# A change to a kernel

A Trainium2 kernel in Tile. Each change is traced through the code before it is run; then its result is given, and at the end why.

## The inputs

From the reference program:

~~~python
kernel_name = 'mk_adj_ffn_d1_adj_256_0109b4'
~~~

The reference program's inputs, by name, type and shape:

~~~text
x: float32 [32, 512, 256]
adj: int32 [512, 512]
L0_gnn_mlp1_w: float32 [256, 512]
L0_gnn_mlp1_b: float32 [512]
L0_gnn_mlp2_w: float32 [512, 256]
L0_gnn_mlp2_b: float32 [256]
L0_gnn_W_fc: float32 [512, 512]
L0_gnn_a_fc: float32 [1024, 1]
L0_gnn_W_hand: float32 [256, 256]
L0_gnn_a_hand: float32 [512, 1]
L0_ffn_W_fx: float32 [256, 512]
L0_ffn_b_fx: float32 [512]
L0_ffn_W_x: float32 [256, 512]
L0_ffn_b_x: float32 [512]
L0_ffn_W_slice: float32 [64, 64]
L0_ffn_b_slice: float32 [64]
L0_ffn_W_q: float32 [64, 64]
L0_ffn_W_k: float32 [64, 64]
L0_ffn_W_v: float32 [64, 64]
L0_ffn_W_out: float32 [512, 256]
L0_ffn_b_out: float32 [256]
L0_ffn_temperature: float32 [1, 8, 1, 1]
~~~

## The kernel

This version passes the check below.

~~~python
from contextlib import ExitStack
import concourse.bass as bass
import concourse.tile as tile
from concourse import mybir
from concourse.masks import make_identity
from concourse._compat import with_exitstack
F32 = mybir.dt.float32
I32 = mybir.dt.int32
AF = mybir.ActivationFunctionType
OP = mybir.AluOpType
AX = mybir.AxisListType
P = 128
ALPHA = 0.2
MASKED = -4.5e16
@with_exitstack
def adj_ffn_kernel(
    ctx: ExitStack,
    tc: tile.TileContext,
    x,
    adj,
    mlp1_w,
    mlp1_b,
    mlp2_w,
    mlp2_b,
    W_fc,
    a_fc,
    W_hand,
    a_hand,
    W_fx,
    b_fx,
    W_x,
    b_x,
    W_slice,
    b_slice,
    W_q,
    W_k,
    W_v,
    W_out,
    b_out,
    temperature,
    out,
):
    nc = tc.nc
    B, N, D = x.shape
    HID = mlp1_w.shape[1]
    NT = N // P
    KD = D // P
    KH = HID // P
    HEADS = temperature.shape[1]
    G = W_slice.shape[1]
    C = W_slice.shape[0]
    INNER = HEADS * C
    NP = INNER // P
    assert G == C == 64 and HEADS * G == 512 and N == 512 and HID == 512 and D == 256
    const = ctx.enter_context(tc.tile_pool(name="const", bufs=1))
    psum = ctx.enter_context(tc.tile_pool(name="psum", bufs=2, space=bass.MemoryType.PSUM))
    def ts(i, n=P):
        return slice(i * n, (i + 1) * n)
    def mm_tile(shape):
        return psum.tile(shape, F32, tag="mm", name="mm", bufs=4)
    def tr_tile(shape):
        return psum.tile(shape, F32, tag="tr", name="tr", bufs=2)
    def sm_tile(shape):
        return psum.tile(shape, F32, tag="sm", name="sm", bufs=2)
    def bcast_dram(ap, n):
        return bass.AP(tensor=ap.tensor, offset=ap.offset, ap=[[0, P], [1, n]])
    xin = ctx.enter_context(tc.tile_pool(name="xin", bufs=3))
    xt = {}
    def load_x(b):
        if b < B:
            xt[b] = xin.tile([P, NT, D], F32, name="xt")
            nc.sync.dma_start(xt[b], x[b].rearrange("(t p) d -> p t d", p=P))
    load_x(0)
    w1 = const.tile([P, KD, HID], F32, name="w1")
    nc.sync.dma_start(w1, mlp1_w.rearrange("(k p) f -> p k f", p=P))
    b1 = const.tile([P, KH], F32, name="b1")
    nc.scalar.dma_start(b1, mlp1_b.rearrange("(m p) -> p m", p=P))
    wfc = const.tile([P, KH, HID], F32, name="wfc")
    nc.scalar.dma_start(wfc, W_fc.rearrange("(k p) f -> p k f", p=P))
    w2 = const.tile([P, KH, D], F32, name="w2")
    nc.sync.dma_start(w2, mlp2_w.rearrange("(k p) f -> p k f", p=P))
    b2 = const.tile([P, KD], F32, name="b2")
    nc.scalar.dma_start(b2, mlp2_b.rearrange("(m p) -> p m", p=P))
    wh = const.tile([P, KD, D], F32, name="wh")
    nc.sync.dma_start(wh, W_hand.rearrange("(k p) f -> p k f", p=P))
    wfx = const.tile([P, KD, INNER], F32, name="wfx")
    nc.scalar.dma_start(wfx, W_fx.rearrange("(k p) f -> p k f", p=P))
    bfx = const.tile([1, INNER], F32, name="bfx")
    nc.scalar.dma_start(bfx, b_fx[None, :])
    bout = const.tile([P, D], F32, name="bout")
    nc.sync.dma_start(bout, bcast_dram(b_out, D))
    ident = const.tile([P, P], F32, name="ident")
    make_identity(nc, ident)
    ones = const.tile([P, 1], F32, name="ones")
    nc.vector.memset(ones, 1.0)
    neg1 = const.tile([P, 1], F32, name="neg1")
    nc.vector.memset(neg1, -1.0)
    mhalf = const.tile([P, NT], F32, name="mhalf")
    nc.vector.memset(mhalf, -0.5)
    def block_diag(name, src):
        t = const.tile([P, P], F32, name=name)
        nc.vector.memset(t, 0.0)
        for s in range(2):
            nc.sync.dma_start(t[ts(s, C), ts(s, C)], src)
        return t
    wq2 = block_diag("wq2", W_q)
    wk2 = block_diag("wk2", W_k)
    tokbd = const.tile([P, NP, P], F32, name="tokbd")
    nc.gpsimd.memset(tokbd, 0.0)
    attbd = const.tile([P, NP, P], F32, name="attbd")
    nc.gpsimd.memset(attbd, 0.0)
    wa1 = const.tile([P, KH, 2], F32, name="wa1")
    wa2 = const.tile([P, KD, 2], F32, name="wa2")
    mbias = const.tile([P, NT, N], F32, name="mbias")
    weff = const.tile([P, KD, INNER], F32, name="weff")
    beff = const.tile([P, INNER], F32, name="beff")
    wvo = const.tile([P, NP, D], F32, name="wvo")
    with tc.tile_pool(name="setup", bufs=1) as sp:
        for w, a, wa, kk, width in ((wfc, a_fc, wa1, KH, HID), (wh, a_hand, wa2, KD, D)):
            ab = sp.tile([P, 2, HID], F32, tag="ab", name="ab", bufs=2)
            nc.sync.dma_start(
                ab[:, :, :width],
                bass.AP(tensor=a.tensor, offset=a.offset, ap=[[0, P], [width, 2], [1, width]]),
            )
            for k in range(kk):
                for s in range(2):
                    scr = sp.tile([P, HID], F32, tag="scr", name="scr", bufs=2)
                    nc.vector.scalar_tensor_tensor(
                        scr[:, :width], w[:, k, :], 1.0, ab[:, s, :width],
                        op0=OP.mult, op1=OP.mult, accum_out=wa[:, k, s : s + 1],
                    )
        adjt = sp.tile([P, NT, N], I32, name="adjt")
        nc.sync.dma_start(adjt, adj.rearrange("(t p) j -> p t j", p=P))
        for t in range(NT):
            nc.vector.tensor_scalar(mbias[:, t, :], adjt[:, t, :], 0.0, None, op0=OP.is_gt)
            nc.vector.tensor_scalar(
                mbias[:, t, :], mbias[:, t, :], -1.0, -MASKED, op0=OP.add, op1=OP.mult
            )
        temp = sp.tile([P, HEADS], F32, name="temp")
        nc.sync.dma_start(temp, bcast_dram(temperature, HEADS))
        nc.vector.tensor_scalar(temp, temp, 0.1, 5.0, op0=OP.max, op1=OP.min)
        rtemp = sp.tile([P, HEADS], F32, name="rtemp")
        nc.vector.reciprocal(rtemp, temp)
        rtemp_b = rtemp[:, :, None].to_broadcast([P, HEADS, G])
        ws2 = sp.tile([P, P], F32, name="ws2")
        nc.vector.memset(ws2, 0.0)
        for s in range(2):
            nc.sync.dma_start(ws2[ts(s, C), ts(s, G)], W_slice)
        wx = sp.tile([P, KD, INNER], F32, name="wx")
        nc.sync.dma_start(wx, W_x.rearrange("(k p) f -> p k f", p=P))
        bxc = sp.tile([P, NP], F32, name="bxc")
        nc.scalar.dma_start(bxc, b_x.rearrange("(m p) -> p m", p=P))
        bsl = sp.tile([P, G], F32, name="bsl")
        nc.scalar.dma_start(bsl, bcast_dram(b_slice, G))
        for k in range(KD):
            pt = tr_tile([P, INNER])
            for p in range(NP):
                nc.tensor.transpose(pt[:, ts(p)], wx[:, k, ts(p)], ident)
            wxT = sp.tile([P, INNER], F32, tag="wxT", name="wxT", bufs=2)
            nc.scalar.copy(wxT, pt)
            pw = mm_tile([P, INNER])
            for p in range(NP):
                nc.tensor.matmul(pw[:, ts(p)], wxT[:, ts(p)], ws2, start=True, stop=True)
            nc.vector.tensor_tensor(
                weff[:, k, :].rearrange("p (h g) -> p h g", g=G),
                pw.rearrange("p (h g) -> p h g", g=G), rtemp_b, op=OP.mult,
            )
        pb = mm_tile([P, INNER])
        for p in range(NP):
            bxb = sp.tile([P, P], F32, tag="bxb", name="bxb", bufs=2)
            nc.vector.tensor_copy(bxb, bxc[:, p : p + 1].to_broadcast([P, P]))
            nc.tensor.matmul(pb[:, ts(p)], bxb, ws2, start=True, stop=True)
        beff3 = beff.rearrange("p (h g) -> p h g", g=G)
        nc.vector.tensor_tensor(
            beff3, pb.rearrange("p (h g) -> p h g", g=G),
            bsl[:, None, :].to_broadcast([P, HEADS, G]), op=OP.add,
        )
        nc.vector.tensor_tensor(beff3, beff3, rtemp_b, op=OP.mult)
        wv2 = sp.tile([P, P], F32, name="wv2")
        nc.vector.memset(wv2, 0.0)
        for s in range(2):
            nc.sync.dma_start(wv2[ts(s, C), ts(s, C)], W_v)
        wo = sp.tile([P, NP, D], F32, name="wo")
        nc.scalar.dma_start(wo, W_out.rearrange("(k p) f -> p k f", p=P))
        pt = tr_tile([P, P])
        nc.tensor.transpose(pt, wv2, ident)
        wv2T = sp.tile([P, P], F32, name="wv2T")
        nc.scalar.copy(wv2T, pt)
        for p in range(NP):
            pv = mm_tile([P, D])
            nc.tensor.matmul(pv, wv2T, wo[:, p, :], start=True, stop=True)
            nc.vector.tensor_copy(wvo[:, p, :], pv)
    work = ctx.enter_context(tc.tile_pool(name="work", bufs=1))
    small = ctx.enter_context(tc.tile_pool(name="small", bufs=3))
    def big(name):
        return work.tile([P, 4, 512], F32, tag="big", name=name, bufs=6)
    def med(name, shape=(P, 4, 256)):
        return work.tile(list(shape), F32, tag="med", name=name, bufs=8)
    def layernorm(src, dst):
        st = small.tile([P, NT, nc.vector.BN_STATS_DIM], F32, name="st")
        mv = small.tile([P, NT, nc.vector.BN_AGGR_DIM], F32, name="mv")
        for t in range(NT):
            nc.vector.bn_stats(st[:, t, :], src[:, t, :])
        for t in range(NT):
            nc.vector.bn_aggr(mv[:, t, :], st[:, t, :])
        rstd = small.tile([P, NT], F32, name="rstd")
        nc.gpsimd.tensor_scalar(rstd, mv[:, :, 1], 1e-5, None, op0=OP.add)
        nc.gpsimd.tensor_tensor(rstd, rstd, mhalf, op=OP.pow)
        for t in range(NT):
            nc.vector.tensor_scalar(
                dst[:, t, :D], src[:, t, :], mv[:, t, 0:1], rstd[:, t : t + 1],
                op0=OP.subtract, op1=OP.mult,
            )
    def transpose_features(src, dst):
        for k in range(KD):
            pt = tr_tile([P, N])
            for t in range(NT):
                nc.tensor.transpose(pt[:, ts(t)], src[:, t, ts(k)], ident)
            if k % 2:
                nc.vector.tensor_copy(dst[:, k, :], pt)
            else:
                nc.scalar.copy(dst[:, k, :], pt)
    def logit_columns(srcT, wa, kk):
        pf = sm_tile([P, NT, 2])
        for t in range(NT):
            for k in range(kk):
                nc.tensor.matmul(
                    pf[:, t, :], srcT[:, k, ts(t)], wa[:, k, :], start=(k == 0), stop=(k == kk - 1)
                )
        f = small.tile([P, NT, 2], F32, name="f")
        nc.vector.tensor_copy(f, pf)
        return f
    def elu_elu(t, m):
        nc.vector.tensor_scalar(m, t, 0.0, None, op0=OP.min)
        nc.scalar.activation(m, m, AF.Exp)
        nc.scalar.activation(m, m, AF.Exp, bias=neg1)
        nc.vector.scalar_tensor_tensor(t, m, -1.0, t, op0=OP.add, op1=OP.max)
    o1Ts = {}
    def front(b):
        load_x(b + 1)
        xn = med("xn")
        layernorm(xt[b], xn)
        yield
        xnT = med("xnT", (P, KD, N))
        transpose_features(xn, xnT)
        yield
        o0T = work.tile([P, KH, N], F32, name="o0T", bufs=1)
        for m in range(KH):
            pm = mm_tile([P, N])
            for k in range(KD):
                nc.tensor.matmul(
                    pm, w1[:, k, ts(m)], xnT[:, k, :], start=(k == 0), stop=(k == KD - 1)
                )
            nc.scalar.activation(o0T[:, m, :], pm, AF.Relu, bias=b1[:, m : m + 1])
            yield
        f = logit_columns(o0T, wa1, KH)
        h = big("h")
        for t in range(NT):
            pm = mm_tile([P, HID])
            for k in range(KH):
                nc.tensor.matmul(
                    pm, o0T[:, k, ts(t)], wfc[:, k, :], start=(k == 0), stop=(k == KH - 1)
                )
            if t % 2:
                nc.vector.tensor_copy(h[:, t, :], pm)
            else:
                nc.scalar.copy(h[:, t, :], pm)
            if t == 0:
                fm = small.tile([P, 1], F32, name="fm")
                nc.vector.tensor_reduce(fm, f[:, :, 1], axis=AX.X, op=OP.max)
            if t == 1:
                pf = sm_tile([P, P])
                nc.tensor.transpose(pf, fm.to_broadcast([P, P]), ident)
                f2m = small.tile([P, 1], F32, name="f2m")
                nc.vector.tensor_reduce(f2m, pf, axis=AX.X, op=OP.max)
                ex = small.tile([P, 4, NT], F32, name="ex")
                beta = 1.0 - ALPHA
                sc = small.tile([P, NT], F32, name="sc")
                nc.vector.tensor_scalar(sc, f[:, :, 0], f2m, None, op0=OP.add)
                nc.vector.tensor_scalar(ex[:, 0], sc, beta, 0.0, op0=OP.mult, op1=OP.min)
                nc.vector.tensor_scalar(ex[:, 1], sc, -beta, 0.0, op0=OP.mult, op1=OP.min)
                nc.vector.tensor_scalar(ex[:, 2], f[:, :, 1], f2m, None, op0=OP.subtract)
                nc.vector.tensor_scalar(
                    ex[:, 3], f[:, :, 1], f2m, ALPHA, op0=OP.subtract, op1=OP.mult
                )
                nc.scalar.activation(ex, ex, AF.Exp)
            if t == 3:
                acb = work.tile([P, 2, N], F32, name="acb", bufs=1)
                for s in range(2):
                    pt = tr_tile([P, N])
                    for i in range(NT):
                        nc.tensor.transpose(
                            pt[:, ts(i)], ex[:, s, i : i + 1].to_broadcast([P, P]), ident
                        )
                    nc.scalar.copy(acb[:, s, :], pt)
            yield
        pT = big("pT")
        for j in range(NT):
            nc.vector.tensor_scalar(
                pT[:, j, :], acb[:, 1, :], ex[:, 3, j : j + 1], None, op0=OP.mult
            )
            nc.vector.scalar_tensor_tensor(
                pT[:, j, :], acb[:, 0, :], ex[:, 2, j : j + 1], pT[:, j, :],
                op0=OP.mult, op1=OP.max,
            )
        yield
        o1T = big("o1T")
        o1Ts[b] = o1T
        pd = sm_tile([P, NT])
        late = []
        def finish(i, u):
            pt = tr_tile([P, KH, P])
            for m in range(KH):
                nc.tensor.transpose(pt[:, m, :], u[:, ts(m)], ident)
            nc.vector.tensor_tensor(o1T[:, :, ts(i)], pt, o0T[:, :, ts(i)], op=OP.add)
        for i in range(NT):
            for j in range(NT):
                nc.tensor.matmul(
                    pd[:, i : i + 1], pT[:, j, ts(i)], ones, start=(j == 0), stop=(j == NT - 1)
                )
        rd = small.tile([P, NT], F32, name="rd")
        nc.vector.reciprocal(rd, pd)
        for i in range(NT):
            pm = mm_tile([P, HID])
            for j in range(NT):
                nc.tensor.matmul(
                    pm, pT[:, j, ts(i)], h[:, j, :], start=(j == 0), stop=(j == NT - 1)
                )
            u = work.tile([P, HID], F32, name="u", bufs=2)
            m = work.tile([P, HID], F32, name="m", bufs=2)
            nc.vector.tensor_scalar(u, pm, rd[:, i : i + 1], None, op0=OP.mult)
            elu_elu(u, m)
            late.append((i, u))
            yield
            if i:
                finish(*late.pop(0))
        yield
        finish(*late.pop(0))
        yield
    def back(b):
        o1T = o1Ts.pop(b)
        o2T = med("o2T", (P, KD, N))
        for m in range(KD):
            pm = mm_tile([P, N])
            for k in range(KH):
                nc.tensor.matmul(
                    pm, w2[:, k, ts(m)], o1T[:, k, :], start=(k == 0), stop=(k == KH - 1)
                )
            nc.scalar.activation(o2T[:, m, :], pm, AF.Relu, bias=b2[:, m : m + 1])
            yield
        f = logit_columns(o2T, wa2, KD)
        h = med("h2")
        for t2 in range(NT // 2):
            pm = mm_tile([P, 2, D])
            for s in range(2):
                for k in range(KD):
                    nc.tensor.matmul(
                        pm[:, s, :], o2T[:, k, ts(2 * t2 + s)], wh[:, k, :],
                        start=(k == 0), stop=(k == KD - 1),
                    )
            nc.vector.tensor_copy(h[:, ts(t2, 2), :], pm)
        f2b = work.tile([P, N], F32, name="f2b", bufs=1)
        pt = tr_tile([P, N])
        for j in range(NT):
            nc.tensor.transpose(pt[:, ts(j)], f[:, j, 1:2].to_broadcast([P, P]), ident)
        nc.scalar.copy(f2b, pt)
        yield
        r2 = med("r2")
        for t2 in range(NT // 2):
            pt = tr_tile([P, 2, D])
            for s in range(2):
                for k in range(KD):
                    nc.tensor.transpose(pt[:, s, ts(k)], o2T[:, k, ts(2 * t2 + s)], ident)
            nc.scalar.copy(r2[:, ts(t2, 2), :], pt)
        yield
        pT = big("p2T")
        den = small.tile([P, NT], F32, name="den")
        nmax = small.tile([P, NT], F32, name="nmax")
        late = []
        def turn(i, e):
            pt = tr_tile([P, NT, P])
            for j in range(NT):
                nc.tensor.transpose(pt[:, j, :], e[:, ts(j)], ident)
            if i % 2:
                nc.vector.tensor_copy(pT[:, :, ts(i)], pt)
            else:
                nc.scalar.copy(pT[:, :, ts(i)], pt)
        for i in range(NT):
            e = work.tile([P, N], F32, name="e", bufs=2)
            nc.vector.scalar_tensor_tensor(
                e, f2b, f[:, i, 0:1], mbias[:, i, :], op0=OP.add, op1=OP.add
            )
            nc.vector.scalar_tensor_tensor(e, e, ALPHA, e, op0=OP.mult, op1=OP.max)
            nc.vector.tensor_reduce(
                nmax[:, i : i + 1], e, axis=AX.X, op=OP.max, negate=True
            )
            nc.scalar.activation(
                e, e, AF.Exp, bias=nmax[:, i : i + 1], accum_out=den[:, i : i + 1]
            )
            late.append((i, e))
            yield
            if i:
                turn(*late.pop(0))
        yield
        turn(*late.pop(0))
        rd = small.tile([P, NT], F32, name="rd2")
        nc.vector.reciprocal(rd, den)
        yield
        x1 = work.tile([P, NT, D], F32, name="x1", bufs=1)
        for i2 in range(NT // 2):
            pm = mm_tile([P, 2, D])
            for s in range(2):
                i = 2 * i2 + s
                for j in range(NT):
                    nc.tensor.matmul(
                        pm[:, s, :], pT[:, j, ts(i)], h[:, j, :], start=(j == 0), stop=(j == NT - 1)
                    )
            u = work.tile([P, 2, D], F32, name="u", bufs=2)
            m = work.tile([P, 2, D], F32, name="m", bufs=2)
            for s in range(2):
                i = 2 * i2 + s
                nc.scalar.activation(u[:, s, :], pm[:, s, :], AF.Copy, scale=rd[:, i : i + 1])
            elu_elu(u, m)
            nc.vector.tensor_tensor(u, u, r2[:, ts(i2, 2), :], op=OP.add)
            nc.vector.scalar_tensor_tensor(
                x1[:, ts(i2, 2), :], u, 0.0, xt[b][:, ts(i2, 2), :], op0=OP.max, op1=OP.add
            )
            yield
        xn = work.tile([P, NT, D + 1], F32, name="xn2", bufs=1)
        nc.gpsimd.memset(xn[:, :, D : D + 1], 1.0)
        layernorm(x1, xn)
        nc.gpsimd.tensor_tensor(
            x1, x1, bout[:, None, :].to_broadcast([P, NT, D]), op=OP.add
        )
        yield
        xnT = med("xn2T", (P, KD, N))
        transpose_features(xn, xnT)
        yield
        w = big("w")
        wT = big("wT")
        late = []
        def turn_w(t):
            pt = tr_tile([P, NP, P])
            for p in range(NP):
                nc.tensor.transpose(pt[:, p, :], w[:, t, ts(p)], ident)
            nc.scalar.copy(wT[:, :, ts(t)], pt)
        for t in range(NT):
            pm = mm_tile([P, INNER])
            for k in range(KD):
                nc.tensor.matmul(
                    pm, xnT[:, k, ts(t)], weff[:, k, :], start=(k == 0), stop=(k == KD - 1)
                )
            wt = w[:, t, :]
            w3 = wt.rearrange("p (h g) -> p h g", g=G)
            nc.vector.tensor_tensor(wt, pm, beff, op=OP.add)
            mx = small.tile([P, HEADS], F32, name="mx")
            nc.vector.tensor_reduce(mx, w3, axis=AX.X, op=OP.max)
            nc.vector.tensor_tensor(
                w3, w3, mx[:, :, None].to_broadcast([P, HEADS, G]), op=OP.subtract
            )
            nc.scalar.activation(wt, wt, AF.Exp)
            rs = small.tile([P, HEADS], F32, name="rs")
            nc.vector.tensor_reduce(rs, w3, axis=AX.X, op=OP.add)
            nc.vector.reciprocal(rs, rs)
            nc.gpsimd.tensor_tensor(
                w3, w3, rs[:, :, None].to_broadcast([P, HEADS, G]), op=OP.mult
            )
            late.append(t)
            yield
            if t:
                turn_w(late.pop(0))
        yield
        turn_w(late.pop(0))
        yield
        s1 = work.tile([P, NP, D + 1], F32, name="s1", bufs=1)
        for p in range(NP):
            pm = mm_tile([P, D + 1])
            for t in range(NT):
                nc.tensor.matmul(
                    pm, w[:, t, ts(p)], xn[:, t, :], start=(t == 0), stop=(t == NT - 1)
                )
            rn = small.tile([P, 1], F32, name="rn")
            nc.vector.tensor_scalar(rn, pm[:, D : D + 1], 1e-5, None, op0=OP.add)
            nc.vector.reciprocal(rn, rn)
            nc.vector.tensor_scalar(s1[:, p, :], pm, rn, None, op0=OP.mult)
            yield
        s1T = med("s1T", (P, KD, INNER))
        for k in range(KD):
            pt = tr_tile([P, INNER])
            for p in range(NP):
                nc.tensor.transpose(pt[:, ts(p)], s1[:, p, ts(k)], ident)
            nc.scalar.copy(s1T[:, k, :], pt)
        pn = sm_tile([1, INNER])
        for p in range(NP):
            nc.tensor.matmul(pn[:, ts(p)], s1[:, p, D : D + 1], ident, start=True, stop=True)
        nrow = work.tile([1, INNER], F32, name="nrow", bufs=1)
        nc.scalar.copy(nrow, pn)
        yield
        pm = mm_tile([P, NP, P])
        for p in range(NP):
            for k in range(KD):
                nc.tensor.matmul(
                    pm[:, p, :], wfx[:, k, ts(p)], s1T[:, k, ts(p)], start=(k == 0), stop=False
                )
            nc.tensor.matmul(
                pm[:, p, :], bfx[:, ts(p)], nrow[:, ts(p)], start=False, stop=True
            )
        for s in range(2):
            nc.vector.tensor_copy(tokbd[ts(s, C), :, ts(s, G)], pm[ts(s, C), :, ts(s, G)])
        yield
        qbd = work.tile([P, NP, P], F32, name="qbd", bufs=1)
        ks = work.tile([P, NP, G], F32, name="ks", bufs=1)
        pq = mm_tile([P, NP, P])
        nc.tensor.matmul(pq, wq2, tokbd, start=True, stop=True)
        nc.scalar.copy(qbd, pq)
        pk = mm_tile([P, NP, P])
        nc.tensor.matmul(pk, wk2, tokbd, start=True, stop=True)
        for s in range(2):
            nc.vector.tensor_copy(ks[ts(s, C), :, :], pk[ts(s, C), :, ts(s, G)])
        yield
        vo = med("vo")
        for p2 in range(NP // 2):
            pv = mm_tile([P, 2, D])
            for s in range(2):
                p = 2 * p2 + s
                nc.tensor.matmul(pv[:, s, :], tokbd[:, p, :], wvo[:, p, :], start=True, stop=True)
            nc.scalar.copy(vo[:, ts(p2, 2), :], pv)
        psc = sm_tile([P, NP, G])
        for p in range(NP):
            nc.tensor.matmul(psc[:, p, :], qbd[:, p, :], ks[:, p, :], start=True, stop=True)
        amax = small.tile([P, NP], F32, name="amax")
        nc.vector.tensor_reduce(amax, psc, axis=AX.X, op=OP.max)
        sc = work.tile([P, NP, G], F32, name="sc", bufs=1)
        nc.vector.tensor_tensor(
            sc, psc, amax[:, :, None].to_broadcast([P, NP, G]), op=OP.subtract
        )
        for s in range(2):
            nc.scalar.activation(
                attbd[ts(s, G), :, ts(s, G)], sc[ts(s, G), :, :], AF.Exp, scale=C ** -0.5
            )
        ra = small.tile([P, NP], F32, name="ra")
        nc.vector.tensor_reduce(ra, attbd, axis=AX.X, op=OP.add)
        nc.vector.reciprocal(ra, ra)
        yield
        pt = tr_tile([P, NP, P])
        for p in range(NP):
            nc.tensor.transpose(pt[:, p, :], attbd[:, p, :], ident)
        attT = work.tile([P, NP, P], F32, name="attT", bufs=1)
        nc.vector.tensor_copy(attT, pt)
        yield
        gg = med("gg")
        for p2 in range(NP // 2):
            pg = mm_tile([P, 2, D])
            for s in range(2):
                p = 2 * p2 + s
                nc.tensor.matmul(pg[:, s, :], attT[:, p, :], vo[:, p, :], start=True, stop=True)
            for s in range(2):
                p = 2 * p2 + s
                nc.scalar.activation(
                    gg[:, p, :], pg[:, s, :], AF.Copy, scale=ra[:, p : p + 1]
                )
        yield
        y = work.tile([P, NT, D], F32, name="y", bufs=2)
        for t2 in range(NT // 2):
            po = mm_tile([P, 2, D])
            for s in range(2):
                t = 2 * t2 + s
                for p in range(NP):
                    nc.tensor.matmul(
                        po[:, s, :], wT[:, p, ts(t)], gg[:, p, :], start=(p == 0), stop=(p == NP - 1)
                    )
            nc.vector.tensor_tensor(y[:, ts(t2, 2), :], po, x1[:, ts(t2, 2), :], op=OP.add)
            yield
        nc.sync.dma_start(out[b].rearrange("(t p) d -> p t d", p=P), y)
    for b in range(B + 1):
        running = []
        if b:
            running.append(back(b - 1))
        if b < B:
            running.append(front(b))
        while running:
            running = [g for g in running if next(g, running) is not running]
_INS = [
    "x",
    "adj",
    "L0_gnn_mlp1_w",
    "L0_gnn_mlp1_b",
    "L0_gnn_mlp2_w",
    "L0_gnn_mlp2_b",
    "L0_gnn_W_fc",
    "L0_gnn_a_fc",
    "L0_gnn_W_hand",
    "L0_gnn_a_hand",
    "L0_ffn_W_fx",
    "L0_ffn_b_fx",
    "L0_ffn_W_x",
    "L0_ffn_b_x",
    "L0_ffn_W_slice",
    "L0_ffn_b_slice",
    "L0_ffn_W_q",
    "L0_ffn_W_k",
    "L0_ffn_W_v",
    "L0_ffn_W_out",
    "L0_ffn_b_out",
    "L0_ffn_temperature",
]
_OUTS = [((32, 512, 256), "float32")]
def kernel(**inputs):
    import numpy as _np
    import concourse.bacc as _bacc
    import concourse.tile as _tile
    from concourse import mybir as _mybir
    from concourse.bass_utils import run_bass_kernel_spmd as _run
    nc = _bacc.Bacc("TRN2", target_bir_lowering=False, num_devices=1)
    arrays, args = {}, []
    for name in _INS:
        a = _np.ascontiguousarray(inputs[name])
        arrays[f"in_{name}_dram"] = a
        args.append(
            nc.dram_tensor(
                f"in_{name}_dram", a.shape, _mybir.dt.from_np(a.dtype), kind="ExternalInput"
            ).ap()
        )
    for i, (shape, dtype) in enumerate(_OUTS):
        dt = _mybir.dt.from_np(_np.dtype(dtype))
        args.append(nc.dram_tensor(f"out_{i}_dram", shape, dt, kind="ExternalOutput").ap())
    with _tile.TileContext(nc) as tc:
        adj_ffn_kernel(tc, *args)
    r = _run(nc, [arrays], core_ids=[0])
    got = tuple(r.results[0][f"out_{i}_dram"] for i in range(len(_OUTS)))
    return got[0]
~~~

## The check

Each version is built for the chip and then run in the instruction-level simulator with its race detector on. The run must end, and the outputs must be finite and agree with the reference within bounds. A version can fail by a data race, a semaphore race, a deadlock, NaN or inf, wrong values, a read of memory that it has not written, or a refusal by the build. The simulator fills memory that was never written with NaN and refuses most reads of bytes that still belong to an earlier tile. Tile gives a tile its slot at its first write; tiles of one tag take their slots in the order in which the code first writes them, while other ready work may be reordered; a deadlock over slots is found when the kernel is built.

## Change 1, to the kernel above

~~~diff
--- before.py
+++ after.py
@@ -57,11 +57,11 @@
     def ts(i, n=P):
         return slice(i * n, (i + 1) * n)
     def mm_tile(shape):
-        return psum.tile(shape, F32, tag="mm", name="mm", bufs=4)
+        return psum.tile(shape, F32, tag="mm", name="mm", bufs=5)
     def tr_tile(shape):
         return psum.tile(shape, F32, tag="tr", name="tr", bufs=2)
     def sm_tile(shape):
-        return psum.tile(shape, F32, tag="sm", name="sm", bufs=2)
+        return psum.tile(shape, F32, tag="sm", name="sm", bufs=1)
     def bcast_dram(ap, n):
         return bass.AP(tensor=ap.tensor, offset=ap.offset, ap=[[0, P], [1, n]])
     xin = ctx.enter_context(tc.tile_pool(name="xin", bufs=3))
@@ -75,18 +75,22 @@
     nc.sync.dma_start(w1, mlp1_w.rearrange("(k p) f -> p k f", p=P))
     b1 = const.tile([P, KH], F32, name="b1")
     nc.scalar.dma_start(b1, mlp1_b.rearrange("(m p) -> p m", p=P))
-    wfc = const.tile([P, KH, HID], F32, name="wfc")
-    nc.scalar.dma_start(wfc, W_fc.rearrange("(k p) f -> p k f", p=P))
+    HH = HID // 2
+    wfc = const.tile([P, KH, 2, HH + 1], F32, name="wfc")
+    for s in range(2):
+        nc.scalar.dma_start(
+            wfc[:, :, s, :HH], W_fc[:, ts(s, HH)].rearrange("(k p) f -> p k f", p=P)
+        )
     w2 = const.tile([P, KH, D], F32, name="w2")
     nc.sync.dma_start(w2, mlp2_w.rearrange("(k p) f -> p k f", p=P))
     b2 = const.tile([P, KD], F32, name="b2")
     nc.scalar.dma_start(b2, mlp2_b.rearrange("(m p) -> p m", p=P))
-    wh = const.tile([P, KD, D], F32, name="wh")
-    nc.sync.dma_start(wh, W_hand.rearrange("(k p) f -> p k f", p=P))
+    wh = const.tile([P, KD, D + 2], F32, name="wh")
+    nc.sync.dma_start(wh[:, :, :D], W_hand.rearrange("(k p) f -> p k f", p=P))
     wfx = const.tile([P, KD, INNER], F32, name="wfx")
     nc.scalar.dma_start(wfx, W_fx.rearrange("(k p) f -> p k f", p=P))
-    bfx = const.tile([1, INNER], F32, name="bfx")
-    nc.scalar.dma_start(bfx, b_fx[None, :])
+    bfx = const.tile([NP, P], F32, name="bfx")
+    nc.scalar.dma_start(bfx, b_fx.rearrange("(p f) -> p f", p=NP))
     bout = const.tile([P, D], F32, name="bout")
     nc.sync.dma_start(bout, bcast_dram(b_out, D))
     ident = const.tile([P, P], F32, name="ident")
@@ -97,37 +101,38 @@
     nc.vector.memset(neg1, -1.0)
     mhalf = const.tile([P, NT], F32, name="mhalf")
     nc.vector.memset(mhalf, -0.5)
-    def block_diag(name, src):
-        t = const.tile([P, P], F32, name=name)
-        nc.vector.memset(t, 0.0)
-        for s in range(2):
-            nc.sync.dma_start(t[ts(s, C), ts(s, C)], src)
-        return t
-    wq2 = block_diag("wq2", W_q)
-    wk2 = block_diag("wk2", W_k)
+    pick = const.tile([NP, NP, P], F32, name="pick")
+    nc.vector.tensor_copy(pick, ident[:NP, :NP, None].to_broadcast([NP, NP, P]))
     tokbd = const.tile([P, NP, P], F32, name="tokbd")
     nc.gpsimd.memset(tokbd, 0.0)
+    qbd = const.tile([P, NP, P], F32, name="qbd")
+    nc.gpsimd.memset(qbd, 0.0)
     attbd = const.tile([P, NP, P], F32, name="attbd")
     nc.gpsimd.memset(attbd, 0.0)
-    wa1 = const.tile([P, KH, 2], F32, name="wa1")
-    wa2 = const.tile([P, KD, 2], F32, name="wa2")
     mbias = const.tile([P, NT, N], F32, name="mbias")
     weff = const.tile([P, KD, INNER], F32, name="weff")
     beff = const.tile([P, INNER], F32, name="beff")
     wvo = const.tile([P, NP, D], F32, name="wvo")
+    wqk = const.tile([P, P], F32, name="wqk")
     with tc.tile_pool(name="setup", bufs=1) as sp:
-        for w, a, wa, kk, width in ((wfc, a_fc, wa1, KH, HID), (wh, a_hand, wa2, KD, D)):
+        for a, width in ((a_fc, HID), (a_hand, D)):
             ab = sp.tile([P, 2, HID], F32, tag="ab", name="ab", bufs=2)
             nc.sync.dma_start(
                 ab[:, :, :width],
                 bass.AP(tensor=a.tensor, offset=a.offset, ap=[[0, P], [width, 2], [1, width]]),
             )
-            for k in range(kk):
+            for k in range(width // P):
                 for s in range(2):
                     scr = sp.tile([P, HID], F32, tag="scr", name="scr", bufs=2)
+                    if width == HID:
+                        w_k, wa = wfc[:, k, :, :HH], wfc[:, k, s, HH : HH + 1]
+                        a_s = ab[:, s, :].rearrange("p (s f) -> p s f", s=2)
+                        scr_k = scr.rearrange("p (s f) -> p s f", s=2)
+                    else:
+                        w_k, wa = wh[:, k, :D], wh[:, k, D + s : D + s + 1]
+                        a_s, scr_k = ab[:, s, :D], scr[:, :D]
                     nc.vector.scalar_tensor_tensor(
-                        scr[:, :width], w[:, k, :], 1.0, ab[:, s, :width],
-                        op0=OP.mult, op1=OP.mult, accum_out=wa[:, k, s : s + 1],
+                        scr_k, w_k, 1.0, a_s, op0=OP.mult, op1=OP.mult, accum_out=wa
                     )
         adjt = sp.tile([P, NT, N], I32, name="adjt")
         nc.sync.dma_start(adjt, adj.rearrange("(t p) j -> p t j", p=P))
@@ -176,24 +181,32 @@
             bsl[:, None, :].to_broadcast([P, HEADS, G]), op=OP.add,
         )
         nc.vector.tensor_tensor(beff3, beff3, rtemp_b, op=OP.mult)
-        wv2 = sp.tile([P, P], F32, name="wv2")
-        nc.vector.memset(wv2, 0.0)
-        for s in range(2):
-            nc.sync.dma_start(wv2[ts(s, C), ts(s, C)], W_v)
+        def twice_transposed(name, src):
+            t = sp.tile([P, P], F32, name=name)
+            nc.vector.memset(t, 0.0)
+            for s in range(2):
+                nc.sync.dma_start(t[ts(s, C), ts(s, C)], src)
+            pt = tr_tile([P, P])
+            nc.tensor.transpose(pt, t, ident)
+            tT = sp.tile([P, P], F32, name=name + "T")
+            nc.scalar.copy(tT, pt)
+            return tT
+        wqT = twice_transposed("wq2", W_q)
+        wkT = twice_transposed("wk2", W_k)
+        pw = mm_tile([P, P])
+        nc.tensor.matmul(pw, wqT, wkT, start=True, stop=True)
+        nc.vector.tensor_copy(wqk, pw)
+        wv2T = twice_transposed("wv2", W_v)
         wo = sp.tile([P, NP, D], F32, name="wo")
         nc.scalar.dma_start(wo, W_out.rearrange("(k p) f -> p k f", p=P))
-        pt = tr_tile([P, P])
-        nc.tensor.transpose(pt, wv2, ident)
-        wv2T = sp.tile([P, P], F32, name="wv2T")
-        nc.scalar.copy(wv2T, pt)
         for p in range(NP):
             pv = mm_tile([P, D])
             nc.tensor.matmul(pv, wv2T, wo[:, p, :], start=True, stop=True)
             nc.vector.tensor_copy(wvo[:, p, :], pv)
     work = ctx.enter_context(tc.tile_pool(name="work", bufs=1))
     small = ctx.enter_context(tc.tile_pool(name="small", bufs=3))
-    def big(name):
-        return work.tile([P, 4, 512], F32, tag="big", name=name, bufs=6)
+    def big(name, shape=(P, 4, 512)):
+        return work.tile(list(shape), F32, tag="big", name=name, bufs=6)
     def med(name, shape=(P, 4, 256)):
         return work.tile(list(shape), F32, tag="med", name=name, bufs=8)
     def layernorm(src, dst):
@@ -220,21 +233,15 @@
                 nc.vector.tensor_copy(dst[:, k, :], pt)
             else:
                 nc.scalar.copy(dst[:, k, :], pt)
-    def logit_columns(srcT, wa, kk):
-        pf = sm_tile([P, NT, 2])
-        for t in range(NT):
-            for k in range(kk):
-                nc.tensor.matmul(
-                    pf[:, t, :], srcT[:, k, ts(t)], wa[:, k, :], start=(k == 0), stop=(k == kk - 1)
-                )
-        f = small.tile([P, NT, 2], F32, name="f")
-        nc.vector.tensor_copy(f, pf)
-        return f
-    def elu_elu(t, m):
-        nc.vector.tensor_scalar(m, t, 0.0, None, op0=OP.min)
-        nc.scalar.activation(m, m, AF.Exp)
+    def elu_elu(parts, m, u):
+        for v, rd, cols in parts:
+            nc.scalar.activation(m[:, cols], v, AF.Exp, scale=rd)
         nc.scalar.activation(m, m, AF.Exp, bias=neg1)
-        nc.vector.scalar_tensor_tensor(t, m, -1.0, t, op0=OP.add, op1=OP.max)
+        nc.vector.tensor_scalar(m, m, 1.0, -1.0, op0=OP.min, op1=OP.add)
+        for v, rd, cols in parts:
+            nc.vector.scalar_tensor_tensor(
+                u[:, cols], v, rd, m[:, cols], op0=OP.mult, op1=OP.max
+            )
     o1Ts = {}
     def front(b):
         load_x(b + 1)
@@ -253,47 +260,46 @@
                 )
             nc.scalar.activation(o0T[:, m, :], pm, AF.Relu, bias=b1[:, m : m + 1])
             yield
-        f = logit_columns(o0T, wa1, KH)
-        h = big("h")
+        h = big("h", (P, NT, 2, HH + 1))
         for t in range(NT):
-            pm = mm_tile([P, HID])
-            for k in range(KH):
-                nc.tensor.matmul(
-                    pm, o0T[:, k, ts(t)], wfc[:, k, :], start=(k == 0), stop=(k == KH - 1)
-                )
-            if t % 2:
-                nc.vector.tensor_copy(h[:, t, :], pm)
-            else:
-                nc.scalar.copy(h[:, t, :], pm)
-            if t == 0:
-                fm = small.tile([P, 1], F32, name="fm")
-                nc.vector.tensor_reduce(fm, f[:, :, 1], axis=AX.X, op=OP.max)
-            if t == 1:
-                pf = sm_tile([P, P])
-                nc.tensor.transpose(pf, fm.to_broadcast([P, P]), ident)
-                f2m = small.tile([P, 1], F32, name="f2m")
-                nc.vector.tensor_reduce(f2m, pf, axis=AX.X, op=OP.max)
-                ex = small.tile([P, 4, NT], F32, name="ex")
-                beta = 1.0 - ALPHA
-                sc = small.tile([P, NT], F32, name="sc")
-                nc.vector.tensor_scalar(sc, f[:, :, 0], f2m, None, op0=OP.add)
-                nc.vector.tensor_scalar(ex[:, 0], sc, beta, 0.0, op0=OP.mult, op1=OP.min)
-                nc.vector.tensor_scalar(ex[:, 1], sc, -beta, 0.0, op0=OP.mult, op1=OP.min)
-                nc.vector.tensor_scalar(ex[:, 2], f[:, :, 1], f2m, None, op0=OP.subtract)
-                nc.vector.tensor_scalar(
-                    ex[:, 3], f[:, :, 1], f2m, ALPHA, op0=OP.subtract, op1=OP.mult
-                )
-                nc.scalar.activation(ex, ex, AF.Exp)
-            if t == 3:
-                acb = work.tile([P, 2, N], F32, name="acb", bufs=1)
-                for s in range(2):
-                    pt = tr_tile([P, N])
-                    for i in range(NT):
-                        nc.tensor.transpose(
-                            pt[:, ts(i)], ex[:, s, i : i + 1].to_broadcast([P, P]), ident
-                        )
-                    nc.scalar.copy(acb[:, s, :], pt)
-            yield
+            for s in range(2):
+                pm = mm_tile([P, HH + 1])
+                for k in range(KH):
+                    nc.tensor.matmul(
+                        pm, o0T[:, k, ts(t)], wfc[:, k, s, :], start=(k == 0), stop=(k == KH - 1)
+                    )
+                if s:
+                    nc.vector.tensor_copy(h[:, t, s, :], pm)
+                else:
+                    nc.scalar.copy(h[:, t, s, :], pm)
+            yield
+        f1, f2 = h[:, :, 0, HH], h[:, :, 1, HH]
+        fm = small.tile([P, 1], F32, name="fm")
+        nc.vector.tensor_reduce(fm, f2, axis=AX.X, op=OP.max)
+        pf = sm_tile([P, P])
+        nc.tensor.transpose(pf, fm.to_broadcast([P, P]), ident)
+        f2m = small.tile([P, 1], F32, name="f2m")
+        nc.vector.tensor_reduce(f2m, pf, axis=AX.X, op=OP.max)
+        ex = small.tile([P, 4, NT], F32, name="ex")
+        beta = 1.0 - ALPHA
+        sc = small.tile([P, NT], F32, name="sc")
+        nc.vector.tensor_scalar(sc, f1, f2m, None, op0=OP.add)
+        nc.vector.tensor_scalar(ex[:, 0], sc, beta, 0.0, op0=OP.mult, op1=OP.min)
+        nc.vector.tensor_scalar(ex[:, 1], sc, -beta, 0.0, op0=OP.mult, op1=OP.min)
+        nc.vector.tensor_scalar(ex[:, 2], f2, f2m, None, op0=OP.subtract)
+        nc.vector.tensor_scalar(ex[:, 3], f2, f2m, ALPHA, op0=OP.subtract, op1=OP.mult)
+        nc.scalar.activation(ex, ex, AF.Exp)
+        yield
+        nc.vector.memset(f1, 1.0)
+        acb = work.tile([P, 2, N], F32, name="acb", bufs=1)
+        for s in range(2):
+            pt = tr_tile([P, N])
+            for i in range(NT):
+                nc.tensor.transpose(
+                    pt[:, ts(i)], ex[:, s, i : i + 1].to_broadcast([P, P]), ident
+                )
+            nc.scalar.copy(acb[:, s, :], pt)
+        yield
         pT = big("pT")
         for j in range(NT):
             nc.vector.tensor_scalar(
@@ -306,7 +312,6 @@
         yield
         o1T = big("o1T")
         o1Ts[b] = o1T
-        pd = sm_tile([P, NT])
         late = []
         def finish(i, u):
             pt = tr_tile([P, KH, P])
@@ -314,22 +319,18 @@
                 nc.tensor.transpose(pt[:, m, :], u[:, ts(m)], ident)
             nc.vector.tensor_tensor(o1T[:, :, ts(i)], pt, o0T[:, :, ts(i)], op=OP.add)
         for i in range(NT):
-            for j in range(NT):
-                nc.tensor.matmul(
-                    pd[:, i : i + 1], pT[:, j, ts(i)], ones, start=(j == 0), stop=(j == NT - 1)
-                )
-        rd = small.tile([P, NT], F32, name="rd")
-        nc.vector.reciprocal(rd, pd)
-        for i in range(NT):
-            pm = mm_tile([P, HID])
-            for j in range(NT):
-                nc.tensor.matmul(
-                    pm, pT[:, j, ts(i)], h[:, j, :], start=(j == 0), stop=(j == NT - 1)
-                )
-            u = work.tile([P, HID], F32, name="u", bufs=2)
-            m = work.tile([P, HID], F32, name="m", bufs=2)
-            nc.vector.tensor_scalar(u, pm, rd[:, i : i + 1], None, op0=OP.mult)
-            elu_elu(u, m)
+            pms = [mm_tile([P, HH + 1]), mm_tile([P, HH])]
+            for s, pm in enumerate(pms):
+                for j in range(NT):
+                    nc.tensor.matmul(
+                        pm, pT[:, j, ts(i)], h[:, j, s, : HH + 1 - s],
+                        start=(j == 0), stop=(j == NT - 1),
+                    )
+            rd = small.tile([P, 1], F32, name="rd")
+            nc.vector.reciprocal(rd, pms[0][:, HH : HH + 1])
+            u = work.tile([P, HID], F32, tag="u", name="u", bufs=2)
+            m = work.tile([P, HID], F32, tag="m", name="m", bufs=2)
+            elu_elu([(pm[:, :HH], rd, ts(s, HH)) for s, pm in enumerate(pms)], m, u)
             late.append((i, u))
             yield
             if i:
@@ -348,21 +349,21 @@
                 )
             nc.scalar.activation(o2T[:, m, :], pm, AF.Relu, bias=b2[:, m : m + 1])
             yield
-        f = logit_columns(o2T, wa2, KD)
-        h = med("h2")
-        for t2 in range(NT // 2):
-            pm = mm_tile([P, 2, D])
-            for s in range(2):
-                for k in range(KD):
-                    nc.tensor.matmul(
-                        pm[:, s, :], o2T[:, k, ts(2 * t2 + s)], wh[:, k, :],
-                        start=(k == 0), stop=(k == KD - 1),
-                    )
-            nc.vector.tensor_copy(h[:, ts(t2, 2), :], pm)
+        h = work.tile([P, NT, D + 2], F32, name="h2", bufs=1)
+        for t in range(NT):
+            pm = mm_tile([P, D + 2])
+            for k in range(KD):
+                nc.tensor.matmul(
+                    pm, o2T[:, k, ts(t)], wh[:, k, :], start=(k == 0), stop=(k == KD - 1)
+                )
+            if t % 2:
+                nc.vector.tensor_copy(h[:, t, :], pm)
+            else:
+                nc.scalar.copy(h[:, t, :], pm)
         f2b = work.tile([P, N], F32, name="f2b", bufs=1)
         pt = tr_tile([P, N])
         for j in range(NT):
-            nc.tensor.transpose(pt[:, ts(j)], f[:, j, 1:2].to_broadcast([P, P]), ident)
+            nc.tensor.transpose(pt[:, ts(j)], h[:, j, D + 1 : D + 2].to_broadcast([P, P]), ident)
         nc.scalar.copy(f2b, pt)
         yield
         r2 = med("r2")
@@ -388,7 +389,7 @@
         for i in range(NT):
             e = work.tile([P, N], F32, name="e", bufs=2)
             nc.vector.scalar_tensor_tensor(
-                e, f2b, f[:, i, 0:1], mbias[:, i, :], op0=OP.add, op1=OP.add
+                e, f2b, h[:, i, D : D + 1], mbias[:, i, :], op0=OP.add, op1=OP.add
             )
             nc.vector.scalar_tensor_tensor(e, e, ALPHA, e, op0=OP.mult, op1=OP.max)
             nc.vector.tensor_reduce(
@@ -413,14 +414,13 @@
                 i = 2 * i2 + s
                 for j in range(NT):
                     nc.tensor.matmul(
-                        pm[:, s, :], pT[:, j, ts(i)], h[:, j, :], start=(j == 0), stop=(j == NT - 1)
+                        pm[:, s, :], pT[:, j, ts(i)], h[:, j, :D], start=(j == 0), stop=(j == NT - 1)
                     )
-            u = work.tile([P, 2, D], F32, name="u", bufs=2)
-            m = work.tile([P, 2, D], F32, name="m", bufs=2)
-            for s in range(2):
-                i = 2 * i2 + s
-                nc.scalar.activation(u[:, s, :], pm[:, s, :], AF.Copy, scale=rd[:, i : i + 1])
-            elu_elu(u, m)
+            u = work.tile([P, 2, D], F32, tag="u", name="u", bufs=2)
+            m = work.tile([P, 2, D], F32, tag="m", name="m", bufs=2)
+            elu_elu(
+                [(pm[:, s, :], rd[:, 2 * i2 + s : 2 * i2 + s + 1], s) for s in range(2)], m, u
+            )
             nc.vector.tensor_tensor(u, u, r2[:, ts(i2, 2), :], op=OP.add)
             nc.vector.scalar_tensor_tensor(
                 x1[:, ts(i2, 2), :], u, 0.0, xt[b][:, ts(i2, 2), :], op0=OP.max, op1=OP.add
@@ -490,33 +490,32 @@
             for p in range(NP):
                 nc.tensor.transpose(pt[:, ts(p)], s1[:, p, ts(k)], ident)
             nc.scalar.copy(s1T[:, k, :], pt)
-        pn = sm_tile([1, INNER])
-        for p in range(NP):
-            nc.tensor.matmul(pn[:, ts(p)], s1[:, p, D : D + 1], ident, start=True, stop=True)
-        nrow = work.tile([1, INNER], F32, name="nrow", bufs=1)
-        nc.scalar.copy(nrow, pn)
+        pn = sm_tile([NP, P])
+        nc.tensor.transpose(pn, s1[:, :, D], ident)
+        nrow = work.tile([NP, NP, P], F32, name="nrow", bufs=1)
+        nc.vector.tensor_tensor(
+            nrow, pick, pn[:, None, :].to_broadcast([NP, NP, P]), op=OP.mult
+        )
         yield
         pm = mm_tile([P, NP, P])
         for p in range(NP):
             for k in range(KD):
                 nc.tensor.matmul(
-                    pm[:, p, :], wfx[:, k, ts(p)], s1T[:, k, ts(p)], start=(k == 0), stop=False
-                )
-            nc.tensor.matmul(
-                pm[:, p, :], bfx[:, ts(p)], nrow[:, ts(p)], start=False, stop=True
-            )
+                    pm[:, p, :], wfx[:, k, ts(p)], s1T[:, k, ts(p)],
+                    start=(p == 0 and k == 0), stop=False,
+                )
+        nc.tensor.matmul(pm, bfx, nrow, start=False, stop=True)
+        def diagonal(dst, src):
+            nc.vector.tensor_copy(dst(0), src(0))
+            nc.scalar.copy(dst(1), src(1))
+        tok = work.tile([P, NP, G], F32, name="tok", bufs=1)
+        diagonal(lambda s: tok[ts(s, C), :, :], lambda s: pm[ts(s, C), :, ts(s, G)])
         for s in range(2):
-            nc.vector.tensor_copy(tokbd[ts(s, C), :, ts(s, G)], pm[ts(s, C), :, ts(s, G)])
-        yield
-        qbd = work.tile([P, NP, P], F32, name="qbd", bufs=1)
-        ks = work.tile([P, NP, G], F32, name="ks", bufs=1)
-        pq = mm_tile([P, NP, P])
-        nc.tensor.matmul(pq, wq2, tokbd, start=True, stop=True)
-        nc.scalar.copy(qbd, pq)
-        pk = mm_tile([P, NP, P])
-        nc.tensor.matmul(pk, wk2, tokbd, start=True, stop=True)
-        for s in range(2):
-            nc.vector.tensor_copy(ks[ts(s, C), :, :], pk[ts(s, C), :, ts(s, G)])
+            nc.gpsimd.tensor_copy(tokbd[ts(s, C), :, ts(s, G)], tok[ts(s, C), :, :])
+        yield
+        pq = mm_tile([P, NP, G])
+        nc.tensor.matmul(pq, wqk, tok, start=True, stop=True)
+        diagonal(lambda s: qbd[ts(s, C), :, ts(s, G)], lambda s: pq[ts(s, C), :, :])
         yield
         vo = med("vo")
         for p2 in range(NP // 2):
@@ -527,7 +526,7 @@
             nc.scalar.copy(vo[:, ts(p2, 2), :], pv)
         psc = sm_tile([P, NP, G])
         for p in range(NP):
-            nc.tensor.matmul(psc[:, p, :], qbd[:, p, :], ks[:, p, :], start=True, stop=True)
+            nc.tensor.matmul(psc[:, p, :], qbd[:, p, :], tok[:, p, :], start=True, stop=True)
         amax = small.tile([P, NP], F32, name="amax")
         nc.vector.tensor_reduce(amax, psc, axis=AX.X, op=OP.max)
         sc = work.tile([P, NP, G], F32, name="sc", bufs=1)
~~~

### Trace

1. The hunks in order.
- PSUM tags: "mm" 4 to 5, "sm" 2 to 1.
- `wfc` becomes [P,4,2,257], `wh` [P,2,258], `bfx` [4,128].
- Const: `wq2`, `wk2`, `wa1`, `wa2` go; `pick`, `qbd` (zeroed) and `wqk` come.
- Setup: the `accum_out` columns land inside `wfc` and `wh`.
- `twice_transposed` builds `wqT`, `wkT`, `wv2T`; `wqk` is the product of `wqT` and `wkT`.
- `big` takes a shape; `logit_columns` goes; `elu_elu` is rewritten.
- Front: `h` is [P,4,2,257], with logits in column 256, the s=0 one later overwritten with 1.0; `pd` goes.
- Back: `h2` leaves "med" for its own slot; `nrow` is [4,4,128]; one bias matmul; `tok`, `qbd`, scores through `wqk`.

2. PSUM banks. 5 + 2 + 1 = 8 tiles, each of at most 2048 bytes: `[P, HH + 1]` is 1028 bytes. The Trainium skill's PSUM page gives 8 banks of 2 KiB per partition, so the space is exactly filled.
With one "sm" slot, can two such tiles be needed together? `pf` is read by `f2m` at once, `pn` by the `nrow` multiply, `psc` by `amax` and `sc`. None crosses a yield, and none of those reads needs another "sm" tile. For "mm", `pms` needs two slots at once, and both are read inside `elu_elu` before `yield`. No cycle here.

3. Setup columns. For `width == HID`, `w_k` is [P,2,256], `a_s` and `scr_k` are [P,2,256], and `wa` is [P,1] at `wfc[:, k, s, 256]`. k runs 0..3 and s 0..1, so all eight extra columns are written. The DMA fills `wfc[:, :, s, :HH]` from columns s*256 on, matching a split of `ab[:, s, :]` at 256. For `wh`, k is 0..1 and columns 256, 257 are written. Every byte that later matmuls read through `wfc[:, k, s, :]` or `wh[:, k, :]` therefore has a writer before it in code order, on tiles Tile tracks.

4. Do the three `twice_transposed` calls collide in a bufs=1 pool? `wqT` and `wkT` must both live at `matmul(pw, wqT, wkT)`. If tags came from the Python variable `tT`, they would share one slot. The removed `block_diag` made `wq2` and `wk2` the same way, from one variable `t` in a bufs=1 pool, and both stayed live for the whole passing kernel. So the `name=` argument separates them, and "wq2T", "wk2T", "wv2T" are distinct.

5. Score algebra. `matmul` gives lhsT.T @ rhs, so `wqk` = Wq Wkᵀ per block. `pq` = wqkᵀ tok = Wk Wqᵀ tok. `psc` = qbdᵀ tok = tokᵀ Wq Wkᵀ tok, which is q·k as before. `tok[64s:64s+64, p, :]` takes `pm` rows and columns of the same s. `qbd` gets only diagonal blocks over its memset zeros, so head pairs stay apart. The two engines reading `pm` in `diagonal` touch partitions 0-63 and 64-127, which are different quadrants. GpSimd copies only from `tok` in SBUF. The result is the same product.

6. Bias group. `start=(p == 0 and k == 0)` is issued once. By the PSUM page of the Trainium skill, the flag clears the bits of the whole 2 KiB bank over the written quadrants; M is 128, so all four. p=0,k=0 overwrites columns 0-127; p=0,k=1 adds. p=1,k=0 finds clear bits and overwrites; p=1,k=1 adds; likewise to p=3. The final `matmul(pm, bfx, nrow)` adds over all 512 columns with K=4.
Its value at (m,p,f) is the sum over q of bfx[q,m]·pick[q,p]·pn[q,f] = bfx[p,m]·pn[p,f]. `pick` is the 4x4 identity broadcast over f, and `bfx[p]` is b_fx[128p..]. `pn` is the transpose of `s1[:, :, D]`, [128,4] to [4,128]. The multiply takes one PSUM input. It matches the old per-p bias.

7. Front logits. For t = 0, 1 and 3, each s writes `h[:, t, s, :]` in full (257). `f1` and `f2` are columns 256 of s=0 and s=1. `sc` reads `f1` before `nc.vector.memset(f1, 1.0)` in code order, so Tile orders the overwrite after it. Then for i = 0..3, the s=0 matmul uses 257 columns, whose last is the sum of pT, and s=1 uses 256. `rd` reads `pms[0][:, 256:257]`. The denominator is the old `pd`.

8. `elu_elu`. With t = v·rd: m = exp(t), then exp(m − 1), then min(·,1) − 1, then max(t, m). For t < 0 this is exp(exp(t)−1)−1, which exceeds t; for t > 0 it is max(t, 0). The old clamp before Exp is gone. Can it overflow? exp(m − 1) passes the fp32 range once exp(t) exceeds about 89, t about 4.5. An inf would then be reduced by `op0=OP.min` to 1, giving 0, with no inf − inf or 0·inf following. The output stays finite. Whether t reaches 4.5 depends on weights not printed; t is a softmax average of `h`, which pulls it down. An inf on the way remains possible but is not shown.
Shapes: front `cols` is `ts(s, 256)` on [P,512]; back `cols` is integer s on [P,2,256]. Both match `v`.

9. Slots over the interleaving. Back runs first in each round. Its "u" and "m" tiles fall in steps 11 and 12 and are used inside the step. Front reaches its first `u` at step 14, holding at most two (`late`) across yields. They do not interleave in a blocking order.
"big" per round is p2T, h, pT, o1T, w, wT: six tiles for six slots; o1T's reader is the next round's first two back steps, before the slot recurs. "med" drops to eight tiles, with bufs=8. `h2`, bufs=1, is last read in step 12, before the next back writes it.

10. SBUF bytes per partition. Const: w1 4096, wfc 8224, w2 4096, wh 2064, wfx 4096, bfx 512, bout 1024, ident 512, pick 2048, three 2048 block tiles 6144, mbias 8192, weff 4096, beff 2048, wvo 4096, wqk 512, five small tiles 160: 51920. xin 12288. Work: big 49344, med 32768, o0T 8192, u and m 8192, acb 4096, h2 4128, f2b 2048, e 4096, x1 4096, xn2 and s1 8224, nrow 2048, tok and sc 2048, attT 2048, y 8192: 139520. Small is about 1824. The sum is about 205552, against about 208 KiB on the SBUF page. It fits by about 7 KB. The setup pool has closed before these open.

11. Weighing. No step left a certain fault. The riskiest new access is the accumulation of p = 1..3 with no start of its own; it is closed by `start=(p == 0 and k == 0)` being issued first into that bank. The residue is the unclamped Exp in step 8, whose inf would be absorbed by the `OP.min`. The forecast is that the version passes.

Verdict before the run: it passes the check (chance of passing: 84 in 100).

### Result

The version produced NaN or inf.

~~~text
NonfiniteError: dt.float32@m_704_set:[[512, 128], [1, 512]]_acted has 237 nonfinite elements, 0.36163330078125%
~~~

## Trying a fix

Step 8 named it. The 237 elements are 0.3616% of 128 x 512, the whole `m` that `bias=neg1` writes; the first Exp writes 256 columns per call. The check refuses that inf before `op0=OP.min`. The scaled value must be clamped to 0 before either Exp, covering front and back.

~~~diff
--- before.py
+++ after.py
@@ -236,5 +236,6 @@
     def elu_elu(parts, m, u):
         for v, rd, cols in parts:
-            nc.scalar.activation(m[:, cols], v, AF.Exp, scale=rd)
+            nc.vector.tensor_scalar(m[:, cols], v, rd, 0.0, op0=OP.mult, op1=OP.min)
+        nc.scalar.activation(m, m, AF.Exp)
         nc.scalar.activation(m, m, AF.Exp, bias=neg1)
         nc.vector.tensor_scalar(m, m, 1.0, -1.0, op0=OP.min, op1=OP.add)
~~~

With v·rd at most 0, the first Exp gives at most about 1 and the second about 1, so neither can overflow; positive values still come from the final max. No tile, slot or byte is added, and the pointer-and-immediate form already stands in the `ex[:, 3]` line. The first fault may have hidden one in the later back stages, such as the bias group or `wqk`, but those recount correctly. A pass is likely. Chance of passing: 88 in 100.

The patched version passed the check.

The pass confirms that clamping v·rd before both Exp lines removes the overflow; it does not show which caller raised it, and the patched version was not run on a chip. The patch cures the fault in `elu_elu`, which serves front and back. It gives up the scale fused into the first Exp, and adds a VectorE pass per part. The 1.0 clamp in `op0=OP.min, op1=OP.add` is left almost idle.

## Why change 1 failed

The check lists NaN or inf among the failures, and the message shows that an intermediate result is tested too, so an inf that a later line absorbs still fails the version. Before the change, `nc.vector.tensor_scalar(m, t, 0.0, None, op0=OP.min)` stood ahead of both Exp lines and held each result to about 1.

By the arithmetic of the code a chip's final values would be unharmed, if VectorE's min takes +inf to 1. This was not run.

The trace in hindsight. Step 8 found the place and the threshold, then closed it wrongly: "The output stays finite". It judged the final output, while the check fails a version by NaN or inf without limiting that to the outputs. It also leaned on the claim that t "is a softmax average of `h`, which pulls it down". An average is bounded only by the values of `h`, and no printed line bounds those below 4.5.

Step 11 repeated the error by calling the unclamped Exp a residue whose inf "would be absorbed". The input values are not printed, so certainty was out of reach, but the lost bound was plain and deserved a forecast of failure by NaN or inf.

Steps 2, 9 and 10 on banks, slots and bytes hold. Step 7's "t = 0, 1 and 3" should cover t = 2 as well. The patched version passed with one clamp moved back ahead of the exponentials, so no second fault showed.

To carry over. When a change moves a clamp from before an exponential to after it, bound the exponential's own result for both signs of its input, above all with Exp inside Exp. If the check tests intermediates, a later min that absorbs the inf does not save the version.
